# A change to a kernel

A Trainium2 kernel in raw Bass. Each change is traced through the code before it is run; then its result is given, and at the end why.

## The kernel

This version passes the check below. Parts that the changes do not touch are left out, as marked.

~~~python
from contextlib import ExitStack, contextmanager
import numpy as np
import concourse.bass as bass
from concourse import mybir
F32 = mybir.dt.float32
BF16 = mybir.dt.bfloat16
U32 = mybir.dt.uint32
I32 = mybir.dt.int32
ALU = mybir.AluOpType
ACT = mybir.ActivationFunctionType
X = mybir.AxisListType.X
B, N, D = 16, 65, 64
T = B * N
IPC = 4
CH = IPC * N
NC = T // CH
NEG = -1.0e30
@contextmanager
def stage(nc, tag, *signals):
    sems = {s: nc.alloc_semaphore(f"{tag}_{s}") for s in signals}
    with ExitStack() as stack:
        def sb(name, shape, dt=F32):
            return stack.enter_context(nc.sbuf_tensor(f"{tag}_{name}", shape, dt))
        def ps(name, shape, dt=F32):
            return stack.enter_context(nc.psum_tensor(f"{tag}_{name}", shape, dt))
        yield sems, sb, ps
    nc.clear_and_free_semaphores(list(sems.values()))
    nc.all_engine_barrier()
def wait_alone(engine, signal, value, passed):
# ... lines 30 to 43 stand in the diff
            @block.tensor
            def _(pe):
                if center:
                    for c in range(NC):
                        nc.tensor.matmul(mean_ps[:, c, 0:CH], ones[:, :], tok(src, c), start=True, stop=True).then_inc(s["mean"], 1)
                for c in range(NC):
                    pe.wait_ge(s["squared"], c + 1)
                    nc.tensor.matmul(var_ps[:, c, 0:CH], ones[:, :], tok(sq, c), start=True, stop=True).then_inc(s["var"], 1)
# ... lines 52 to 79 stand in the diff
                        if shift is not None:
                            nc.vector.tensor_scalar(tok(dst, c), tok(dst, c), gain, shift, ALU.mult, ALU.add).then_inc(s["gained"], 1)
                        else:
                            nc.vector.tensor_scalar(tok(dst, c), tok(dst, c), gain, None, ALU.mult).then_inc(s["gained"], 1)
def attention(nc, tag, x, h, wqk, wv, wo, ident, *, heads, hp, scale, bias=None, bo=None, keys=N,
              kv=None, rope=None, gate=None, over_queries=False):
    per = 128 // hp
    nb = heads // per
    nq = wqk.shape[1]
    banks = heads // 4
    PROJ = 5 * N
    img = lambda t, m: t[:, m * N:(m + 1) * N] if isinstance(m, int) else t[:, bass.ds(m * N, N)]
    imgs = lambda t, m: t[:, :, m * N:(m + 1) * N] if isinstance(m, int) else t[:, :, bass.ds(m * N, N)]
    with stage(nc, tag, "x_copied", "kv_copied", "pads", "qk_made", "qk_saved", "v_made", "v_saved", "scores", "masked", "maxed",
# ... lines 94 to 112 left out
        with nc.Block() as block:
# ... lines 114 to 201 left out
            def _(act):
                C = nc.scalar.copy
                def save_qk(m, u):
                    if rope is None:
                        act.wait_ge(s["qk_made"], m + 1)
                        made = psA[u][:, 0:nq * N].rearrange("p (j n) -> p j n", n=N)
                        if not spread_q:
                            C(qx[:, u, :, 0, :], made[:, 0:nb, :])
                        for r in range(per):
                            rows = slice(r * hp, (r + 1) * hp)
                            to = qx[rows, u, :, r, :] if spread_q else kx[rows, u, :, r, 0:N]
                            last = C(to, made[rows, nq - nb:nq, :])
                        last.then_inc(s["qk_saved"], 1)
                def save_v(m, u):
                    act.wait_ge(s["v_made"], m + 1)
                    if spread_q:
                        v_of = vt[:, u, :].rearrange("n (b r two d) -> n b r two d", b=banks, two=2, d=hp)
                        turned = psS[0:N, u, :, :].rearrange("n b (r two c) -> n b r two c", two=2, c=128)
# ... lines 220 to 296 left out
                        V.scalar_tensor_tensor(mine, made, bo, mine, ALU.add, ALU.add).then_inc(s["added"], 1)
                    else:
                        V.tensor_tensor(mine, made, mine, ALU.add).then_inc(s["added"], 1)
# ... lines 300 to 316 left out
def linear_attention(nc, tag, x, h, wq, wkv, wo, bo):
    H, dh, two, nb = 8, 64, 2, 4
    with stage(nc, tag, "wsum", "wmean", "wcentered", "x_copied", "q_made", "kv_made", "q_saved", "squared", "sums",
               "eps", "root", "inverted", "kv_saved", "dots", "dots_saved", "out", "out_saved", "projected", "added") as (s, sb, ps):
        wmean = sb("wmean", [D, 2, 2 * H])
        eps_col = sb("eps", [N, 1])
        xb = sb("xb", [D, two, N])
        q = sb("q", [128, two, nb, N])
        sq = sb("sq", [N, two, 2 * H, dh])
        kv = sb("kv", [N, two, 2 * H, dh])
# ... lines 327 to 332 left out
        steps = B // two
# ... lines 334 to 336 left out
            def _(pool):
                nc.gpsimd.memset(eps_col[:, :], 1e-5).then_inc(s["eps"], 1)
                nc.gpsimd.memset(dots[:, :, :, :], 0.0).then_inc(s["eps"], 1)
                with pool.Fori(0, steps) as i:
                    for u in range(two):
                        nc.gpsimd.tensor_copy(xb[:, u, :], img(x, i, u)).then_inc(s["x_copied"], 1)
                    pool.wait_ge(s["added"], i * two + two)
# ... lines 344 to 412 left out
                        nc.vector.scalar_tensor_tensor(img(h, i, u), psKV[u][0:D, 1, 0:N], bo, img(h, i, u), ALU.add, ALU.add).then_inc(s["added"], 1)
def top2(nc, tag, wT, ident, E, mode, x=None, gw=None, gb=None, scores=None):
    gated = scores is None
    with stage(nc, tag, "logits", "chain", "ones", "tri", "shifted", "exped", "weights", "turned", "saved") as (s, sb, ps):
# ... lines 417 to 428 left out
        with nc.Block() as block:
            @block.gpsimd
            def _(pool):
                nc.gpsimd.memset(tri[:, :, :], 1.0).then_inc(s["ones"], 1)
                pool.wait_ge(s["ones"], 1)
                nc.gpsimd.affine_select(out=tri[:, :, :], in_=tri[:, :, :], compare_op=ALU.is_ge, fill=0.0, base=-1,
                                        pattern=[[1, E], [-1, E]], channel_multiplier=0).then_inc(s["tri"], 1)
            @block.tensor
            def _(pe):
                if gated:
                    for b in range(B):
                        mm = nc.tensor.matmul(logits_ps[:, b, :], x[:, b * N:(b + 1) * N], gw, start=True, stop=True)
                    mm.then_inc(s["logits"], 1)
                pe.wait_ge(s["weights"], 1)
                for b in range(B):
                    mm = nc.tensor.transpose(wT_ps[:, b // IPC, (b % IPC) * N:(b % IPC + 1) * N], z[:, b, :], ident[0:N, 0:N])
                mm.then_inc(s["turned"], 1)
            @block.scalar
            def _(act):
                for n in range(n_exp):
                    act.wait_ge(s["shifted"], n + 1)
                    if mode != "share" and n == n_exp - 1:
                        nc.scalar.activation(z[:, :, :], z[:, :, :], ACT.Exp).then_inc(s["exped"], 1)
                    else:
                        nc.scalar.activation(g[:, :, :], g[:, :, :], ACT.Exp).then_inc(s["exped"], 1)
                act.wait_ge(s["turned"], 1)
                nc.scalar.activation(wT[:, :].rearrange("e (c t) -> e c t", c=NC), wT_ps[:, :, 0:CH], ACT.Copy).then_inc(s["saved"], 1)
            @block.vector
            def _(dve):
                links = [0]
                def link(ins):
                    links[0] += 1
                    ins.then_inc(s["chain"], 1)
                    dve.wait_ge(s["chain"], links[0])
# ... lines 463 to 486 left out
                else:
                    link(V.tensor_reduce(st[:, 0, :], g[:, :, :], X, ALU.max))
                    V.tensor_tensor(z[:, :, :], g[:, :, :], wide(st[:, 0, :]), ALU.subtract).then_inc(s["shifted"], 1)
                    dve.wait_ge(s["exped"], n_exp)
                    link(V.scalar_tensor_tensor(z[:, :, :], rank[:, :, :], 2.0, z[:, :, :], ALU.is_lt, ALU.mult))
# ... lines 492 to 497 stand in the diff
    M = len(W1)
    with stage(nc, tag, "first", "first_saved", "second", "second_saved", "weight", "weighted", "sum", "added") as (s, sb, ps):
        h1 = sb("h1", [128, 2, CH])
        h2 = sb("h2", [128, 2, CH])
        hw = sb("hw", [128, 2, CH])
# ... lines 503 to 510 left out
        with nc.Block() as block:
            @block.tensor
            def _(pe):
                def first(n):
# ... lines 515 to 519 left out
                    nc.tensor.matmul(p1[n % 2][0:n1[m], 0:CH], W1[m], chunk(x, i), start=True, stop=True).then_inc(s["first"], 1)
                def last(n):
# ... lines 522 to 529 left out
                    src = (hw[0:n2[m], gated(i, m) % 2, :] if m else h2[0:n2[m], n % 2, :])
# ... lines 531 to 548 left out
            def _(act):
                for n, (i, m) in enumerate(place):
                    act.wait_ge(s["first"], n + 1)
                    if n >= 2:
                        act.wait_ge(s["second"], n - 1)
                    nc.scalar.activation(h1[0:n1[m], n % 2, :], p1[n % 2][0:n1[m], 0:CH], ACT.Relu, bias=b1[m]).then_inc(s["first_saved"], 1)
                    act.wait_ge(s["second"], n + 1)
                    if n >= 2 and place[n - 2][1]:
                        act.wait_ge(s["weighted"], gated(*place[n - 2]))
                    nc.scalar.activation(h2[0:n2[m], n % 2, :], p2[n % 2][0:n2[m], 0:CH], ACT.Relu, bias=b2[m]).then_inc(s["second_saved"], 1)
            @block.vector
            def _(dve):
                for n, (i, m) in enumerate(place):
                    if m:
                        k = gated(i, m)
                        dve.wait_ge(s["second_saved"], n + 1)
                        dve.wait_ge(s["weight"], k)
                        nc.vector.tensor_tensor(hw[0:n2[m], k % 2, :], h2[0:n2[m], n % 2, :], pw[k % 2][0:n2[m], 0:CH], ALU.mult).then_inc(s["weighted"], 1)
                    if m == M - 1:
                        dve.wait_ge(s["sum"], i + 1)
                        nc.vector.scalar_tensor_tensor(chunk(h, i), acc[:, 0:CH], sb3, chunk(h, i), ALU.add, ALU.add).then_inc(s["added"], 1)
PK = 16
NKEY = 64
TT = 104
# ... lines 573 to 585 stand in the diff
        sim2 = sb("sim2", [TT, G2, NKEY])
        top = sb("top", [TT, G2, PK])
        topi = sb("topi", [TT, G2, PK], U32)
        topf = sb("topf", [TT, G2, PK])
# ... lines 590 to 600 left out
        count = sb("count", [TT, PK])
        own = sb("own", [128, H])
        idxT = sb("idxT", [128, T + TG], U32)
        spread = sb("spread", [128, T, H])
        idx = [sb(f"idx{a}", [128, HG], U32) for a in range(2)]
# ... lines 606 to 622 stand in the diff
                P.affine_select(out=own[:, :], in_=own[:, :], compare_op=ALU.is_ge, fill=0.0, base=0, pattern=[[-PK, H]], channel_multiplier=1).then_inc(s["iota_i"], 1)
                pool.wait_ge(s["iota_i"], 2)
                P.affine_select(out=own[:, :], in_=own[:, :], compare_op=ALU.is_ge, fill=0.0, base=PK - 1, pattern=[[PK, H]], channel_multiplier=-1).then_inc(s["consts"], 1)
                pool.wait_ge(s["consts"], 1)
                with pool.Fori(0, T // TG) as n:
                    for a in range(2):
                        wait_alone(pool, s["staged"], n * 2 + (a + 1), s["passed"])
                        for k in range(HG):
                            P.indirect_dma_start(out=got[a * HG + k][:, :], out_offset=None, in_=table,
                                                 in_offset=bass.IndirectOffsetOnAxis(ap=idx[a][:, k:k + 1], axis=0)).then_inc(s[f"gathered{a}"], 16)
            @block.tensor
            def _(pe):
                M = nc.tensor.matmul
                for j in range(4):
                    for c in range(NC):
                        if j * NC + c >= 4:
                            pe.wait_ge(s["q_saved"], j * NC + c - 3)
                        M(psQ[:, (j * NC + c) % 4, 0:CH], wq[:, j, :], chunk(x, c), start=True, stop=True).then_inc(s["q"], 1)
                pe.wait_ge(s["q_saved"], 4 * NC)
                def score(t):
                    pe.wait_ge(s["q_tile"], t + 1)
                    for f in range(G2):
                        r, j = f % 4, f // 4
                        mm = M(psS[:, r, j * NKEY:(j + 1) * NKEY], qb[32 * r:32 * r + 32, j, :], keys[32 * r:32 * r + 32, j, :], start=True, stop=True)
                    mm.then_inc(s["sim"], 1)
                def turn(t):
# ... lines 649 to 655 stand in the diff
                        for a in range(2):
                            pe.wait_ge(s[f"gathered{a}"], (t * rounds + g) * (16 * HG) + 16 * HG)
                            for k in range(HG):
# ... lines 659 to 672 stand in the diff
                C = lambda out, in_: nc.scalar.activation(out, in_, ACT.Copy)
                for j in range(4):
                    for c in range(NC):
                        n = j * NC + c
                        act.wait_ge(s["q"], n + 1)
                        C(chunk(qT[:, j, :], c), psQ[:, n % 4, 0:CH]).then_inc(s["q_saved"], 1)
                act.wait_ge(s["q_saved"], 4 * NC)
                def score(t):
                    C(qb[:, :, :], qT[:, :, bass.ds(t * TT, TT)]).then_inc(s["q_tile"], 1)
# ... lines 682 to 691 left out
                    wait_alone(act, s["index_saved"], tiles, s["passed"])
# ... lines 693 to 711 left out
            def _(dve):
                V = nc.vector
                dve.wait_ge(s["consts"], 1)
                def score(t):
                    links = [0]
                    def link(ins):
                        links[0] += 1
                        ins.then_inc(s["chain"], 1)
                        wait_alone(dve, s["chain"], t * LINKS + links[0], s["passed"])
# ... lines 721 to 752 left out
                    if not isinstance(t, int) or t:
                        dve.wait_ge(s["turned"], t)
                    link(V.scalar_tensor_tensor(row[:, :, :], half_i[:, 1, :, :], float(NKEY), half_i[:, 0, :, :], ALU.mult, ALU.add))
                    V.tensor_tensor(row[:, :, :], row[:, :, :], head0[:, :, :], ALU.add)
                    V.tensor_tensor(wt[:, :, :], best[:, :, :], best[:, :, 0:1].to_broadcast([TT, H, PK]), ALU.subtract).then_inc(s["shifted"], 1)
                    dve.wait_ge(s["exped"], t + 1)
                    link(V.tensor_reduce(st[:, 0, :], wt[:, :, :], X, ALU.add))
                    link(V.reciprocal(st[:, 1, :], st[:, 0, :]))
                    V.tensor_tensor(wt[:, :, :], wt[:, :, :], st[:, 1, :].unsqueeze(2).to_broadcast([TT, H, PK]), ALU.mult).then_inc(s["rows_ready"], 1)
                    dve.wait_ge(s["index_saved"], t + 1)
                    V.tensor_tensor(spread[:, bass.ds(t * TT, TT), :], psT[:, 1, 0:TT].unsqueeze(2).to_broadcast([128, TT, H]),
                                    own[:, :].unsqueeze(1).to_broadcast([128, TT, H]), ALU.mult).then_inc(s["spread"], 1)
# ... lines 765 to 773 stand in the diff
        with nc.Block() as block:
            @block.tensor
            def _(pe):
                for n in range(2 * NC):
                    if n >= 4:
                        pe.wait_ge(s["saved"], n - 3)
                    nc.tensor.matmul(made[n % 4][:, 0:CH], wg[:, n // NC, :], chunk(x, n % NC), start=True, stop=True).then_inc(s["made"], 1)
            @block.scalar
            def _(act):
                for n in range(2 * NC):
                    act.wait_ge(s["made"], n + 1)
                    nc.scalar.activation(chunk(gate[:, n // NC, :], n % NC), made[n % 4][:, 0:CH], ACT.Sigmoid, bias=bg[:, n // NC:n // NC + 1]).then_inc(s["saved"], 1)
            @block.vector
            def _(dve):
                nc.vector.tensor_tensor(h[:, :], h[:, :], x[:, :], ALU.add).then_inc(s["added"], 1)
# ... lines 789 to 835 left out
            def _(act):
                for n in range(len(place)):
                    act.wait_ge(s["up"], n + 1)
                    if n >= 2:
                        act.wait_ge(s["product"], n - 1)
                    nc.scalar.activation(act_sb[:, n % 2, :, :], p1[n % 2][:, :, 0:CH], ACT.Silu).then_inc(s["silu"], 1)
# ... lines 842 to 862 left out
                        V.tensor_tensor(chunk(h, i), chunk(h, i), acc[:, 0:CH], ALU.add).then_inc(s["added"], 1)
def gelu_experts(nc, tag, x, h, wT, pick, w1, b1, w2, b2, experts, hid):
    place = [(i, e) for i in range(NC) for e in range(experts)]
    with stage(nc, tag, "weight", "up", "gelu", "weighted", "sum", "added") as (s, sb, ps):
# ... lines 867 to 871 left out
        with nc.Block() as block:
# ... lines 873 to 894 left out
            def _(act):
                for n, (i, e) in enumerate(place):
                    act.wait_ge(s["up"], n + 1)
                    if n >= 2:
                        act.wait_ge(s["weighted"], n - 1)
                    nc.scalar.activation(act_sb[:, n % 2, :], p1[n % 2][:, 0:CH], ACT.Gelu, bias=b1[:, e:e + 1]).then_inc(s["gelu"], 1)
            @block.vector
            def _(dve):
                for n, (i, e) in enumerate(place):
                    dve.wait_ge(s["gelu"], n + 1)
                    dve.wait_ge(s["weight"], n + 1)
                    nc.vector.tensor_tensor(hw[:, n % 2, :], act_sb[:, n % 2, :], pw[n % 2][:, 0:CH], ALU.mult).then_inc(s["weighted"], 1)
# ... lines 907 to 978 stand in the diff
                        if t >= 2:
                            pe.wait_ge(s["added"], r * NT + (t - 1))
                        for c in range(NC):
                            for k in range(ROUND):
                                mm = M(psC[0:TT, t % 2, c, 0:CH], hot[:, 0, k, t * TT:(t + 1) * TT], hot[:, 1, k, c * CH:(c + 1) * CH],
                                       start=(k == 0), stop=(k == ROUND - 1))
                        mm.then_inc(s["counted"], 1)
                    pe.wait_ge(s["added"], r * NT + NT)
                with pe.Fori(0, ROUNDS) as r:
                    round_(r)
                pe.wait_ge(s["flag_int"], 1)
# ... lines 990 to 993 left out
                for t in range(NT):
                    pe.wait_ge(s["loops"], NT)
                    if t >= 2:
                        pe.wait_ge(s["made"], t - 1)
                    for o in range(NT):
                        mm = nc.tensor.transpose(psC[0:TT, t % 2, o // 4, (o % 4) * TT:(o % 4 + 1) * TT], countT[:, o, t * TT:(t + 1) * TT], ident[0:TT, 0:TT])
                    mm.then_inc(s["turned"], 1)
            @block.vector
            def _(dve):
                links = [0]
                def link(ins):
# ... lines 1005 to 1038 stand in the diff
                    wait_alone(dve, s["rchain"], r * RLINKS + n, s["passed"])
                def round_(r):
                    rlink(r, 1, V.max(top[:, :], key[:, :]))
                    V.match_replace(key[:, :], top[:, :], key[:, :], 0.0)
                    rlink(r, 2, V.tensor_copy(top_u[:, 0, :], top[:, :]))
# ... lines 1044 to 1047 left out
                    for k in range(ROUND):
                        V.tensor_scalar(hot[:, 0, k, :], place[:, :], top_f[:, 0, k:k + 1], None, ALU.is_equal)
                        last = V.tensor_scalar(hot[:, 1, k, :], place[:, :], top_f[:, 1, k:k + 1], None, ALU.is_equal)
                    last.then_inc(s["round_hot"], 1)
                    for t in range(NT):
                        dve.wait_ge(s["counted"], r * NT + (t + 1))
# ... lines 1054 to 1060 stand in the diff
                V.tensor_scalar(flag[:, :], flag[:, :], 1.0, None, ALU.min).then_inc(s["flag"], 1)
                dve.wait_ge(s["flag_int"], 1)
                left = dve.value_load(flag_i[0:1, 0:1], min_val=0, max_val=1)
# ... lines 1064 to 1071 stand in the diff
                    dve.wait_ge(s["turned"], t + 1)
                    for lo, hi in ((0, 8), (8, NT)):
                        last = V.tensor_scalar(absent[:, t, lo * TT:hi * TT].rearrange("p (c n) -> p c n", n=min(4, hi - lo) * TT),
                                               psC[0:TT, t % 2, lo // 4:(hi + 3) // 4, 0:min(4, hi - lo) * TT], 0.5, NEG, ALU.is_lt, ALU.mult)
                    last.then_inc(s["made"], 1)
            @block.scalar
            def _(act):
                act.wait_ge(s["flag"], 2)
                nc.scalar.activation(flag_i[:, :], flag[:, :], ACT.Copy).then_inc(s["flag_int"], 1)
def graph_scores(nc, tag, x, wgat, att, att_col, rows, ident, pick, countT, absent, scores):
    K, E = 4, 4
    W = 32
    two = 2
    with stage(nc, tag, "zeros", "ones", "sel", "made", "saved", "chain", "spread", "maxed", "parts", "turned", "turned_saved",
# ... lines 1086 to 1091 left out
        zero = sb("zero", [TT, CH])
# ... lines 1093 to 1095 left out
        M = sb("m", [TT, NT, K])
# ... lines 1097 to 1104 left out
        sq = sb("sq", [N, B, K * E])
        st = sb("st", [N, 4, B])
        den = sb("den", [N, B, K])
        eps_col = sb("eps", [N, 1])
        psA = ps("banks", [128, 2, NC, 512])
        by_chunk = lambda t: t.rearrange("p (c n) -> p c n", c=NC)
        V = nc.vector
        with nc.Block() as block:
# ... lines 1113 to 1215 left out
            def _(dve):
                links = [0]
                def link(ins):
                    links[0] += 1
                    ins.then_inc(s["chain"], 1)
                    dve.wait_ge(s["chain"], links[0])
# ... lines 1222 to 1224 left out
                made = psA[0:TT, 1, 0, 0:NT * K * E].rearrange("p (t k e) -> p t k e", k=K, e=E)
# ... lines 1226 to 1287 left out
def pool_tokens(nc, tag, x_dram, h, wq, wk, wv, wo, cols, cls, ident):
    H, L, G, R, PAIRS = 8, 64, 64, 4, B // 2
    IH = 2 * H
    with stage(nc, tag, "loaded_even", "loaded_odd", "ones", "masks", "summed", "sums", "regrouped", "meaned", "q_made", "q_saved", "spread", "qk_made", "qk_saved",
# ... lines 1292 to 1308 left out
        psC = ps("c", [128, 2, 512])
        psA = ps("ka", [128, 2, 512])
        psS = ps("s", [128, 2, 512])
        psT = [ps(f"t{p}", [128, 512]) for p in range(2)]
        V = nc.vector
# ... lines 1314 to 1326 left out
        with nc.Block() as block:
            @block.sync
            def _(sp):
                for n in range(PAIRS):
                    if n >= 2:
                        sp.wait_ge(s["regrouped"], (n - 1) * 8)
                    sp.dma_start(x[:, n % 2, :], x_dram[2 * n:2 * n + 2].rearrange("i d w h -> (i d) (w h)")).then_inc(s["loaded_odd" if n % 2 else "loaded_even"], 16)
# ... lines 1334 to 1417 left out
            def _(act):
# ... lines 1419 to 1431 left out
                def back(n, u):
                    act.wait_ge(s["p_turned"], n + 1)
                    for p in range(2):
                        half = slice(p * L, (p + 1) * L)
# ... lines 1436 to 1442 left out
            def _(dve):
                def mean(n, u):
# ... lines 1445 to 1471 left out
                def back(n, u):
# ... lines 1473 to 1479 left out
                    for i in range(2):
                        made = psC[i * 64:(i + 1) * 64, :, :].rearrange("d c (g i h) -> d i h (c g)", i=2, h=H)[:, i, :, :]
# ... lines 1482 to 1513 left out
                    P.tensor_scalar(alibi[:, head, :], alibi[:, head, :], 0.5 ** (head + 1) * 32.0 ** 0.5, None, ALU.mult).then_inc(s["chain"], 1)
# ... lines 1515 to 1523 left out
            def _(pool):
                nc.gpsimd.memset(window[:, :], NEG).then_inc(s["filled"], 1)
                pool.wait_ge(s["loaded"], 32)
                nc.gpsimd.tensor_scalar(window[:, :], window[:, :], 8.0 ** 0.5, None, ALU.mult).then_inc(s["scaled"], 1)
            @block.sync
            def _(sp):
                sp.wait_ge(s["filled"], 1)
                sp.dma_start(window[0:WS, 0:WS], toeplitz).then_inc(s["loaded"], 16)
                sp.dma_start(window[WS:N, WS:2 * WS], last).then_inc(s["loaded"], 16)
# ... lines 1533 to 1536 left out
            def _(sp):
                for to, source in pairs[0::2]:
                    sp.dma_start(to, source).then_inc(s["loaded"], 16)
                sp.wait_ge(s["loaded"], 16 * len(pairs))
            @block.scalar
            def _(act):
                for to, source in pairs[1::2]:
                    act.dma_start(to, source).then_inc(s["loaded"], 16)
def store(nc, h, out):
    with stage(nc, "store", "stored") as (s, sb, ps):
        with nc.Block() as block:
            @block.sync
            def _(sp):
                sp.dma_start(out, h[:, :]).then_inc(s["stored"], 16)
                sp.wait_ge(s["stored"], 16)
def weights(nc, stack, dram, *names):
    to = {n: stack.enter_context(nc.sbuf_tensor(f"w_{n}", list(dram[n].shape), F32)) for n in names}
    load(nc, "load_" + names[0], [(to[n][tuple(slice(None) for _ in dram[n].shape)], dram[n]) for n in names])
    return to
def tower(nc, dram, out):
    E = 4
    with stage(nc, "tower") as (_, sb, _ps), ExitStack() as stack:
        h, x = sb("h", [D, T]), sb("x", [D, T])
        ones, ident = sb("ones", [D, D]), sb("ident", [128, 128])
# ... lines 1561 to 1566 stand in the diff
            window_bias(nc, window, dram["a2_toeplitz"], dram["a2_last"])
            with ExitStack() as own:
                w = weights(nc, own, dram, "tok_wq", "tok_wk", "tok_wv", "tok_wo", "tok_cols", "cls")
                pool_tokens(nc, "tok", dram["x"], h, w["tok_wq"][:, :], w["tok_wk"][:, :], w["tok_wv"], w["tok_wo"], w["tok_cols"], w["cls"][:, 0:1], ident)
            w = weights(nc, early, dram, "a0_wq", "a0_wkv", "a0_wo", "a0_bo", "f0_gw", "f0_gb", "f0_sW1", "f0_sW2", "f0_sW3", "f0_sb",
# ... lines 1572 to 1581 left out
            layer_norm(nc, "a1_ln", h, x, ones)
            attention(nc, "a1", x, h, w["a1_wqk"], w["a1_wv"][:, :], w["a1_wo"], ident, heads=8, hp=32, scale=32.0 ** -0.5,
                      bias=alibi[:, :, :].rearrange("n (b r) c -> n b r c", r=4), bo=w["a1_bo"][:, 0:1])
        with ExitStack() as own:
# ... lines 1586 to 1592 stand in the diff
            w = weights(nc, own, dram, "a2_wqk", "a2_wv", "a2_wo", "a2_bo", "f2_wgat", "f2_att", "f2_att_col", "f2_rows", "f2_w1", "f2_b1", "f2_w2", "f2_b2")
            layer_norm(nc, "a2_ln", h, x, ones)
            attention(nc, "a2", x, h, w["a2_wqk"], w["a2_wv"][:, :], w["a2_wo"], ident, heads=8, hp=32, scale=8.0 ** -0.5, keys=128,
                      bo=w["a2_bo"][:, 0:1], bias=window[:, :].unsqueeze(1).unsqueeze(1).to_broadcast([N, 2, 4, 128]))
            layer_norm(nc, "f2_ln", h, x, ones)
            scores = own.enter_context(nc.sbuf_tensor("f2_scores", [N, B, E], F32))
# ... lines 1599 to 1605 stand in the diff
        with ExitStack() as own:
            w = weights(nc, own, dram, "a3_wqk", "a3_wv", "a3_wo", "a3_wg", "a3_bg", "a3_cols", "f3_wqk", "f3_wv", "f3_wo", "f3_rope", "f3_cols",
                        "f3_router", "f3_w1", "f3_w3", "f3_w2")
            xn = own.enter_context(nc.sbuf_tensor("xn", [D, T], F32))
# ... lines 1610 to 1617 left out
            attention(nc, "f3_att", xn, x, w["f3_wqk"], w["f3_wv"][:, :], w["f3_wo"], ident, heads=4, hp=32, scale=16.0 ** -0.5, rope=w["f3_rope"],
                      bias=causal[:, :].unsqueeze(1).unsqueeze(1).to_broadcast([N, 1, 4, N]))
# ... lines 1620 to 1633 left out
def lay_out(inputs):
# ... lines 1635 to 1646 left out
    sb = np.zeros((128, 3), np.float32)
# ... lines 1648 to 1655 left out
    keys, values = t("keys_table").reshape(8, 4096, D), t("values_table").reshape(8, 4096, D)
    table = np.empty((8, 4096, 2 * D), np.float32)
    table[0::2, :, :D], table[0::2, :, D:] = keys[0::2], values[0::2]
    table[1::2, :, :D], table[1::2, :, D:] = values[1::2], keys[1::2]
    out.update(f1_wqpk=t("Wq_pk").reshape(D, 4, 128), f1_keys=t("pk_keys").transpose(0, 2, 3, 1).reshape(4, 128, 64).transpose(1, 0, 2),
               f1_table=table.reshape(-1, 2 * D), f1_wq=t("Wq").reshape(D, 4, 128), f1_wo=t("Wo").reshape(4, 128, D).transpose(1, 0, 2))
    t = lambda n: g["L2_attn_" + n]
    w = t("w_qkv").T
    first, second = range(0, 4), range(4, 8)
# ... lines 1665 to 1671 left out
    out.update(f2_wgat=t("W_gat"), f2_att=np.broadcast_to(np.stack([t("att_src").reshape(16), t("att_dst").reshape(16)]), (TT, 2, 16)),
               f2_att_col=t("att_src").reshape(16, 1), f2_rows=np.broadcast_to(np.stack([t("b_gat"), t("ln_gamma"), t("ln_beta")]), (N, 3, 16)),
               f2_w1=t("W1").transpose(1, 0, 2), f2_b1=t("b1").T, f2_w2=t("W2").transpose(1, 0, 2), f2_b2=t("b2"),
               f2_src=t("edge_index")[0], f2_dst=t("edge_index")[1])
# ... lines 1676 to 1695 left out
def kernel(**inputs):
# ... lines 1697 to 1700 left out
    dram = {n[3:]: nc.dram_tensor(n, a.shape, mybir.dt.from_np(a.dtype), kind="ExternalInput").ap() for n, a in arrays.items()}
# ... lines 1702 to 1705 left out
~~~

## The check

Each version is built for the chip and then run in the instruction-level simulator with its race detector on. The run must end, and the outputs must be finite and agree with the reference within bounds. A version can fail by a data race, a semaphore race, a deadlock, NaN or inf, wrong values, a read of memory that it has not written, or a refusal by the build. The simulator fills memory that was never written with NaN and refuses most reads of bytes that still belong to an earlier tile.

## Change 1, to the kernel above

~~~diff
--- before.py
+++ after.py
@@ -30,14 +30,14 @@
     engine.wait_ge(signal, value)
     engine.sem_inc(passed, 1)
 def layer_norm(nc, tag, src, dst, ones, eps=1e-5, center=True, gain=None, shift=None):
-    with stage(nc, tag, "mean", "centered", "squared", "var", "std", "rstd", "normed", "gained", "eps") as (s, sb, ps):
+    with stage(nc, tag, "mean", "centered", "squared", "var", "std", "normed", "gained", "eps") as (s, sb, ps):
         mean_ps = ps("mean", [D, NC, 512]) if center else None
         var_ps = ps("var", [D, NC, 512])
         cent = sb("cent", [D, T])
         sq = sb("sq", [D, T])
-        rstd = sb("rstd", [D, T])
         std = sb("std", [D, T])
         eps_col = sb("eps", [D, 1])
+        unused = sb("unused", [D, 1])
         tok = lambda t, c: t[:, c * CH:(c + 1) * CH]
         base = cent if center else src
         with nc.Block() as block:
@@ -52,28 +52,24 @@
             @block.gpsimd
             def _(pool):
                 nc.gpsimd.memset(eps_col[:, :], eps).then_inc(s["eps"], 1)
+                for c in range(NC):
+                    pool.wait_ge(s["std"], c + 1)
+                    nc.gpsimd.tensor_tensor(tok(dst, c), tok(base, c), tok(std, c), ALU.divide).then_inc(s["normed"], 1)
             @block.scalar
             def _(act):
                 act.wait_ge(s["eps"], 1)
-                for c in range(NC):
-                    if center:
-                        act.wait_ge(s["centered"], c + 1)
-                    nc.scalar.activation(tok(sq, c), tok(base, c), ACT.Square).then_inc(s["squared"], 1)
+                nc.scalar.activation(unused[:, :], eps_col[:, :], ACT.Sqrt)
                 for c in range(NC):
                     act.wait_ge(s["var"], c + 1)
                     nc.scalar.activation(tok(std, c), var_ps[:, c, 0:CH], ACT.Sqrt, bias=eps_col[:, 0:1]).then_inc(s["std"], 1)
             @block.vector
             def _(dve):
-                if center:
-                    for c in range(NC):
+                for c in range(NC):
+                    if center:
                         dve.wait_ge(s["mean"], c + 1)
                         nc.vector.tensor_tensor(tok(cent, c), tok(src, c), mean_ps[:, c, 0:CH], ALU.subtract).then_inc(s["centered"], 1)
-                for c in range(NC):
-                    dve.wait_ge(s["std"], c + 1)
-                    nc.vector.reciprocal(tok(rstd, c), tok(std, c)).then_inc(s["rstd"], 1)
-                for c in range(NC):
-                    dve.wait_ge(s["rstd"], c + 1)
-                    nc.vector.tensor_tensor(tok(dst, c), tok(base, c), tok(rstd, c), ALU.mult).then_inc(s["normed"], 1)
+                        dve.wait_ge(s["centered"], c + 1)
+                    nc.vector.tensor_tensor(tok(sq, c), tok(base, c), tok(base, c), ALU.mult).then_inc(s["squared"], 1)
                 if gain is not None:
                     for c in range(NC):
                         dve.wait_ge(s["normed"], c + 1)
@@ -492,6 +488,10 @@
                     link(V.tensor_reduce(st[:, 0, :], z[:, :, :], X, ALU.add))
                 link(V.reciprocal(st[:, 1, :], st[:, 0, :]))
                 V.tensor_tensor(z[:, :, :], z[:, :, :], wide(st[:, 1, :]), ALU.mult).then_inc(s["weights"], 1)
+KEY = 2048
+LOW = 32
+HIGH = T // LOW + 1
+LC = 46
 def chunk(t, i):
     return t[:, i * CH:(i + 1) * CH]
 def relu_experts(nc, tag, x, h, wT, pick, W1, b1, W2, b2, W3, sb3, eb3):
@@ -573,13 +573,26 @@
 NT = T // TT
 TG = 8
 HG = TG // 2
-def product_keys(nc, tag, x, wq, keys, table, kv, ident):
+def product_keys(nc, tag, x, wq, keys, table, kv, ident, src_ap, dst_ap, key, hist):
     H, G2, SL = 8, 16, slice(None)
     LINKS = 21
     rounds = TT // TG
     early = 8
+    late = rounds - early
+    L = key.shape[1]
+    LP = (NT - 1) * late * LC
+    assert LP >= L
     with stage(nc, tag, "q", "q_saved", "iota_i", "consts", "q_tile", "sim", "sim_saved", "chain", "shifted", "exped", "rows_ready",
-               "turned", "index_saved", "spread", "staged", "gathered0", "gathered1", "weighed", "kv_saved", "passed") as (s, sb, ps):
+               "turned", "index_saved", "spread", "staged", "gathered0", "gathered1", "weighed", "kv_saved", "passed",
+               "edges_loaded", "digit_chain", "zero", "hot", "hot_used", "hist", "hist_saved") as (s, sb, ps):
+        src = sb("src", [128, L], I32)
+        dst = sb("dst", [128, L], I32)
+        srcf = sb("srcf", [128, L])
+        digits = sb("digits", [128, 2, LP], BF16)
+        hot_hi = sb("hot_hi", [128, LC, HIGH], BF16)
+        hot_lo = sb("hot_lo", [128, LC, LOW], BF16)
+        digit = sb("digit", [128, HIGH], BF16)
+        zero = sb("zero", [128, HIGH], BF16)
         qT = sb("qT", [128, 4, T])
         qb = sb("qb", [128, 4, TT])
         sim = sb("sim", [TT, G2, NKEY])
@@ -606,17 +619,24 @@
         got = [sb(f"got{n}", [128, 128]) for n in range(TG)]
         psQ = ps("s", [128, 4, 512])
         psS = psQ[0:TT, :, :]
-        psT = ps("t", [128, 2, 512])
+        psT = ps("t", [128, 2, 256])
+        psH = ps("h", [128, 512])[0:HIGH, 0:LOW]
         psG = [ps(f"g{a}", [128, 512]) for a in range(2)]
         full = [TT, H, PK, PK]
         with nc.Block() as block:
             def gather_at(t, g):
                 return t * TT + g * TG
+            @block.sync
+            def _(sp):
+                sp.dma_start(src[:, :], src_ap.rearrange("(p l) -> p l", p=128)).then_inc(s["edges_loaded"], 16)
+                sp.dma_start(dst[:, :], dst_ap.rearrange("(p l) -> p l", p=128)).then_inc(s["edges_loaded"], 16)
             @block.gpsimd
             def _(pool):
                 P = nc.gpsimd
                 P.iota(head0[:, :, :], [[NKEY * NKEY, H], [0, PK]], base=0, channel_multiplier=0, allow_small_or_imprecise_dtypes=True)
                 P.iota(count[:, :], [[1, PK]], base=0, channel_multiplier=0, allow_small_or_imprecise_dtypes=True)
+                P.iota(digit[:, :], [[1, HIGH]], base=0, channel_multiplier=0, allow_small_or_imprecise_dtypes=True)
+                P.memset(zero[:, :], 0.0).then_inc(s["zero"], 1)
                 P.memset(own[:, :], 1.0).then_inc(s["iota_i"], 1)
                 pool.wait_ge(s["iota_i"], 1)
                 P.memset(idxT[:, T:T + TG], 0)
@@ -649,7 +669,7 @@
                     pe.wait_ge(s["rows_ready"], t + 1)
                     nc.tensor.transpose(psT[:, 0, 0:TT], row[:, :, :].rearrange("n h k -> n (h k)"), ident[0:TT, 0:TT])
                     nc.tensor.transpose(psT[:, 1, 0:TT], wt[:, :, :].rearrange("n h k -> n (h k)"), ident[0:TT, 0:TT]).then_inc(s["turned"], 1)
-                def weigh(t, first, steps):
+                def weigh(t, first, steps, count_edges=False):
                     wait_alone(pe, s["spread"], t + 1, s["passed"])
                     with pe.Fori(0, steps) as k_:
                         g = k_ + first
@@ -659,14 +679,23 @@
                                 mm = M(psG[a][:, k * H:(k + 1) * H], got[a * HG + k][:, :],
                                        spread[:, bass.ds(gather_at(t, g) + (a * HG + k), 1), :].rearrange("p o h -> p (o h)"), start=True, stop=True)
                             mm.then_inc(s["weighed"], 1)
+                        if count_edges:
+                            pe.wait_ge(s["hot"], t * late + k_ + 1)
+                            for k in range(LC):
+                                mm = M(psH, hot_hi[:, k, :], hot_lo[:, k, :], start=False, stop=False, skip_group_check=True)
+                            mm.then_inc(s["hot_used"], 1)
                         pe.wait_ge(s["kv_saved"], (t * rounds + g) * 2 + 2)
+                pe.wait_ge(s["zero"], 1)
+                M(psH, zero[:, :], zero[:, 0:LOW], start=True, stop=False)
+                pe.sem_inc(s["hot_used"], 1)
                 score(0)
                 turn(0)
                 with pe.Fori(0, NT - 1) as t:
                     score(t + 1)
                     weigh(t, 0, early)
                     turn(t + 1)
-                    weigh(t, early, rounds - early)
+                    weigh(t, early, late, count_edges=True)
+                M(psH, zero[:, :], zero[:, 0:LOW], start=False, stop=True).then_inc(s["hist"], 1)
                 weigh(NT - 1, 0, rounds)
             @block.scalar
             def _(act):
@@ -765,9 +794,40 @@
                     assert links[0] <= LINKS, links
                     while links[0] < LINKS:
                         link(V.tensor_copy(st[:, 0, 0:1], st[:, 1, 0:1]))
+                def digits_and_keys():
+                    links = [0]
+                    def link(ins):
+                        links[0] += 1
+                        ins.then_inc(s["digit_chain"], 1)
+                        dve.wait_ge(s["digit_chain"], links[0])
+                    hi, lo = digits[:, 0, 0:L], digits[:, 1, 0:L]
+                    V.memset(digits[:, :, L:], 2.0 * LOW)
+                    dve.wait_ge(s["edges_loaded"], 32)
+                    link(V.tensor_copy(srcf[:, :], src[:, :]))
+                    link(V.tensor_copy(key[:, :], dst[:, :]))
+                    link(V.tensor_scalar(src[:, :], dst[:, :], 5, None, ALU.logical_shift_right))
+                    link(V.tensor_copy(hi, src[:, :]))
+                    link(V.tensor_scalar(src[:, :], dst[:, :], LOW - 1, None, ALU.bitwise_and))
+                    link(V.tensor_copy(lo, src[:, :]))
+                    true = src[:, :].bitcast(F32)
+                    link(V.tensor_scalar(true, srcf[:, :], float(T - 1), None, ALU.is_lt))
+                    link(V.scalar_tensor_tensor(lo, true, 2.0 * LOW, lo, ALU.mult, ALU.add))
+                    link(V.scalar_tensor_tensor(true, key[:, :], float(T), true, ALU.is_lt, ALU.mult))
+                    link(V.scalar_tensor_tensor(key[:, :], key[:, :], float(KEY), srcf[:, :], ALU.mult, ALU.add))
+                    link(V.scalar_tensor_tensor(key[:, :], key[:, :], 1.0, true, ALU.add, ALU.mult))
                 score(0)
+                digits_and_keys()
                 with dve.Fori(0, NT - 1) as t:
                     score(t + 1)
+                    with dve.Fori(0, late) as k:
+                        wait_alone(dve, s["hot_used"], t * late + k + 1, s["passed"])
+                        cols = lambda d: digits[:, d, bass.ds((t * late + k) * LC, LC)]
+                        for d, (to, n) in enumerate(((hot_hi, HIGH), (hot_lo, LOW))):
+                            last = V.tensor_tensor(to[:, :, :], cols(d).unsqueeze(2).to_broadcast([128, LC, n]),
+                                                   digit[:, 0:n].unsqueeze(1).to_broadcast([128, LC, n]), ALU.is_equal)
+                        last.then_inc(s["hot"], 1)
+                dve.wait_ge(s["hist"], 1)
+                V.tensor_copy(hist[:, :], psH).then_inc(s["hist_saved"], 1)
 def gate_values(nc, tag, x, h, wg, bg, gate):
     with stage(nc, tag, "made", "saved", "added") as (s, sb, ps):
         made = [ps(f"g{k}", [128, 512]) for k in range(4)]
@@ -907,72 +967,39 @@
                     if e == experts - 1:
                         dve.wait_ge(s["sum"], i + 1)
                         nc.vector.tensor_tensor(chunk(h, i), chunk(h, i), acc[:, 0:CH], ALU.add).then_inc(s["added"], 1)
-M_ALL = 16 * 1024
 ROUND = 8
 ROUNDS = 3
-def edge_counts(nc, tag, src_ap, dst_ap, ident, countT, absent):
-    E = src_ap.shape[0]
-    L = E // 128
-    LOW = 32
-    HIGH = T // LOW + 1
-    CK = 32
-    steps = L // (2 * CK)
-    KEY = 2048
-    with stage(nc, tag, "loaded", "chain", "iota", "hot", "hot_used", "zeros", "hist", "hist_saved", "hist_out", "hist_in", "rchain",
-               "round_hot", "counted", "added", "flag", "flag_int", "rounds_done", "loops", "turned", "made", "passed") as (s, sb, ps):
-        src = sb("src", [128, L], I32)
-        dst = sb("dst", [128, L], I32)
-        key = sb("key", [128, L])
-        srcf = sb("srcf", [128, L])
-        dig = sb("dig", [128, 2, L], BF16)
-        count = sb("count", [128, HIGH + 1], BF16)
-        hot_hi = sb("hot_hi", [128, 2, CK, HIGH], BF16)
-        hot_lo = sb("hot_lo", [128, 2, CK, LOW], BF16)
+def edge_counts(nc, tag, key, hist, ident, countT, absent):
+    L = key.shape[1]
+    with stage(nc, tag, "chain", "iota", "zeros", "hist_out", "hist_in", "rchain",
+               "round_hot", "counted", "added", "flag", "flag_int", "loops", "turned", "made", "passed") as (s, sb, ps):
         place = sb("place", [128, T])
-        zero = sb("zero", [128, T], BF16)
         hot = sb("hot", [128, 2, ROUND, T], BF16)
         top = sb("top", [128, ROUND])
         top_u = sb("top_u", [128, 3, ROUND], U32)
         top_f = sb("top_f", [128, 2, ROUND])
         flag = sb("flag", [128, 1])
         flag_i = sb("flag_i", [128, 1], I32)
-        hist = sb("hist", [HIGH, LOW])
         hist_dram = nc.dram_tensor(f"{tag}_hist_dram", (HIGH * LOW,), F32).ap()
         psC = ps("c", [128, 2, 4, 512])
-        psH = psC[0:HIGH, 0, 0, 0:LOW]
         V = nc.vector
         with nc.Block() as block:
             @block.sync
             def _(sp):
-                sp.dma_start(src[:, :], src_ap.rearrange("(p l) -> p l", p=128)).then_inc(s["loaded"], 16)
-                sp.dma_start(dst[:, :], dst_ap.rearrange("(p l) -> p l", p=128)).then_inc(s["loaded"], 16)
-                sp.wait_ge(s["hist_saved"], 1)
                 sp.dma_start(hist_dram.rearrange("(a b) -> a b", b=LOW), hist[:, :]).then_inc(s["hist_out"], 16)
                 sp.wait_ge(s["hist_out"], 16)
-                sp.wait_ge(s["rounds_done"], 1)
+                sp.wait_ge(s["zeros"], 1)
                 sp.dma_start(countT[TT - 1:TT, NT - 1, :], hist_dram[0:T].rearrange("(a n) -> a n", a=1)).then_inc(s["hist_in"], 16)
             @block.gpsimd
             def _(pool):
                 P = nc.gpsimd
-                P.iota(count[:, :], [[1, HIGH + 1]], base=0, channel_multiplier=0, allow_small_or_imprecise_dtypes=True)
                 P.iota(place[:, :], [[1, T]], base=0, channel_multiplier=0, allow_small_or_imprecise_dtypes=True).then_inc(s["iota"], 1)
-                P.memset(zero[:, :], 0.0).then_inc(s["zeros"], 1)
                 P.memset(countT[:, :, :], 0.0).then_inc(s["zeros"], 1)
                 pool.wait_ge(s["flag"], 1)
                 P.partition_all_reduce(flag[:, :], flag[:, :], 128, bass.bass_isa.ReduceOp.max).then_inc(s["flag"], 1)
             @block.tensor
             def _(pe):
                 M = nc.tensor.matmul
-                pe.wait_ge(s["zeros"], 1)
-                M(psH, zero[:, 0:HIGH], zero[:, 0:LOW], start=True, stop=False)
-                with pe.Fori(0, steps) as i:
-                    for a in range(2):
-                        pe.wait_ge(s["hot"], i * 2 + (a + 1))
-                        for k in range(CK):
-                            mm = M(psH, hot_hi[:, a, k, :], hot_lo[:, a, k, :], start=False, stop=False, skip_group_check=True)
-                        mm.then_inc(s["hot_used"], 1)
-                M(psH, zero[:, 0:HIGH], zero[:, 0:LOW], start=False, stop=True).then_inc(s["hist"], 1)
-                pe.wait_ge(s["hist_saved"], 1)
                 def round_(r):
                     pe.wait_ge(s["round_hot"], r + 1)
                     for t in range(NT):
@@ -1005,34 +1032,7 @@
                     links[0] += 1
                     ins.then_inc(s["chain"], 1)
                     dve.wait_ge(s["chain"], links[0])
-                dve.wait_ge(s["loaded"], 32)
                 dve.wait_ge(s["iota"], 1)
-                link(V.tensor_copy(srcf[:, :], src[:, :]))
-                link(V.tensor_copy(key[:, :], dst[:, :]))
-                link(V.tensor_scalar(src[:, :], dst[:, :], 5, None, ALU.logical_shift_right))
-                link(V.tensor_copy(dig[:, 0, :], src[:, :]))
-                link(V.tensor_scalar(src[:, :], dst[:, :], LOW - 1, None, ALU.bitwise_and))
-                link(V.tensor_copy(dig[:, 1, :], src[:, :]))
-                true = src[:, :].bitcast(F32)
-                link(V.tensor_scalar(true, srcf[:, :], float(T - 1), None, ALU.is_lt))
-                link(V.scalar_tensor_tensor(dig[:, 1, :], true, 2.0 * LOW, dig[:, 1, :], ALU.mult, ALU.add))
-                link(V.scalar_tensor_tensor(true, key[:, :], float(T), true, ALU.is_lt, ALU.mult))
-                link(V.scalar_tensor_tensor(key[:, :], key[:, :], float(KEY), srcf[:, :], ALU.mult, ALU.add))
-                link(V.scalar_tensor_tensor(key[:, :], key[:, :], 1.0, true, ALU.add, ALU.mult))
-                def hist_half(i, a):
-                    cols = lambda d: dig[:, d, bass.ds(i * (2 * CK) + a * CK, CK)]
-                    for d, (to, n) in enumerate(((hot_hi, HIGH), (hot_lo, LOW))):
-                        last = V.tensor_tensor(to[:, a, :, :], cols(d).unsqueeze(2).to_broadcast([128, CK, n]),
-                                               count[:, 0:n].unsqueeze(1).to_broadcast([128, CK, n]), ALU.is_equal)
-                    last.then_inc(s["hot"], 1)
-                hist_half(0, 0)
-                hist_half(0, 1)
-                with dve.Fori(0, steps - 1) as i:
-                    for a in range(2):
-                        dve.wait_ge(s["hot_used"], i * 2 + (a + 1))
-                        hist_half(i + 1, a)
-                dve.wait_ge(s["hist"], 1)
-                V.tensor_copy(hist[:, :], psH).then_inc(s["hist_saved"], 1)
                 RLINKS = 6
                 def rlink(r, n, ins):
                     ins.then_inc(s["rchain"], 1)
@@ -1054,7 +1054,8 @@
                         V.tensor_tensor(countT[:, t, :].rearrange("p (c n) -> p c n", c=NC), countT[:, t, :].rearrange("p (c n) -> p c n", c=NC),
                                         psC[0:TT, t % 2, :, 0:CH], ALU.add).then_inc(s["added"], 1)
                     rlink(r, 6, V.tensor_copy(top_u[:, 0, 0:1], top_u[:, 1, 0:1]))
-                dve.wait_ge(s["zeros"], 2)
+                dve.wait_ge(s["zeros"], 1)
+                dve.wait_ge(s["hist_in"], 16)
                 with dve.Fori(0, ROUNDS) as r:
                     round_(r)
                 link(V.tensor_reduce(flag[:, :], key[:, :], X, ALU.max))
@@ -1064,8 +1065,6 @@
                 with dve.If(left > 0):
                     with dve.Fori(ROUNDS, L // ROUND) as r:
                         round_(r)
-                V.tensor_copy(top[:, 0:1], flag[:, :]).then_inc(s["rounds_done"], 1)
-                dve.wait_ge(s["hist_in"], 16)
                 for t in range(NT):
                     V.tensor_tensor(countT[:, t, t * TT:(t + 1) * TT], countT[:, t, t * TT:(t + 1) * TT], ident[0:TT, 0:TT], ALU.add).then_inc(s["loops"], 1)
                 for t in range(NT):
@@ -1561,6 +1560,7 @@
         pick = sb("pick", [8, 8, 128])
         causal, window = sb("causal", [N, N]), sb("window", [N, 2 * 64])
         wT = sb("wt", [8, T])
+        key, hist = sb("key", [128, dram["f2_src"].shape[0] // 128]), sb("hist", [HIGH, LOW])
         with ExitStack() as early:
             alibi = early.enter_context(nc.sbuf_tensor("alibi", [N, 8, N], F32))
             constants(nc, ones, ident, pick, causal, alibi)
@@ -1586,7 +1586,7 @@
             w = weights(nc, own, dram, "f1_wqpk", "f1_keys", "f1_wq", "f1_wo")
             layer_norm(nc, "f1_ln", h, x, ones)
             kv = own.enter_context(nc.sbuf_tensor("f1_kv", [128, 8, T], F32))
-            product_keys(nc, "f1_keys", x, w["f1_wqpk"], w["f1_keys"], dram["f1_table"], kv, ident)
+            product_keys(nc, "f1_keys", x, w["f1_wqpk"], w["f1_keys"], dram["f1_table"], kv, ident, dram["f2_src"], dram["f2_dst"], key, hist)
             attention(nc, "f1", x, h, w["f1_wq"], None, w["f1_wo"], ident, heads=8, hp=64, scale=64.0 ** -0.5, kv=kv,
                       bias=causal[:, :].unsqueeze(1).unsqueeze(1).to_broadcast([N, 2, 4, N]))
         with ExitStack() as own:
@@ -1599,7 +1599,7 @@
             with ExitStack() as graph:
                 countT = graph.enter_context(nc.sbuf_tensor("f2_count", [TT, NT, T], F32))
                 absent = graph.enter_context(nc.sbuf_tensor("f2_absent", [TT, NT, T], F32))
-                edge_counts(nc, "f2_edges", dram["f2_src"], dram["f2_dst"], ident, countT, absent)
+                edge_counts(nc, "f2_edges", key, hist, ident, countT, absent)
                 graph_scores(nc, "f2_gat", x, w["f2_wgat"][:, :], w["f2_att"], w["f2_att_col"][:, 0:1], w["f2_rows"], ident, pick, countT, absent, scores)
             top2(nc, "f2_top", wT[0:E], ident, E, "softmax", scores=scores)
             gelu_experts(nc, "f2", x, h, wT[0:E], pick[0:E], w["f2_w1"], w["f2_b1"], w["f2_w2"], w["f2_b2"][:, :], E, 2 * D)
~~~

### Trace

1. Hunks in order.
   - `layer_norm`: `rstd` goes and `unused` comes. Square moves to Vector, and a divide on GpSimd increments `normed`.
   - Globals `KEY`, `LOW`, `HIGH`, `LC` are added.
   - `product_keys`: new tiles `src`, `dst`, `srcf`, `digits`, `hot_hi`, `hot_lo`, `digit`, `zero`. `psT` shrinks to [128,2,256] and `psH` is new. A sync block loads the edges. New semaphores include `zero`, `hot`, `hot_used`, `hist`.
   - PE: a histogram inside the late `weigh`. Vector: `digits_and_keys`, an inner loop and a copy to `hist`.
   - `edge_counts`: the histogram and key building leave, and the `hist_in` wait moves ahead of the rounds.
   - `tower`: `key` and `hist` are allocated and passed.

2. `layer_norm`, centered, c=0. Vector waits `mean`>=1, writes `cent`, waits `centered`>=1, then squares into `sq` and increments `squared`. PE waits `squared`>=1, ACT waits `var`>=1 and increments `std`, and Pool waits `std`>=1 before it reads `cent` and `std`. The last trip, c=3, uses value 4 throughout. Does Pool see `cent` complete? The path centered, squared, var, std closes that.

3. With `center` false, `base` is `src`, and Vector's squares need no preceding write. If `dst` were `src`, Pool would write chunk c only after the squares of chunk c finished, through `std`; chunks are disjoint. The gain code waits `normed` c+1, so it follows Pool's write. All Pool operands lie in SBUF. Each Q7 core handles its own 16 partitions, so the divide crosses none. The Trainium skill does not say whether that engine takes `divide`; this remains a small risk of refusal.

4. `unused` is written from `eps_col` after `eps`>=1 and is never read. `std` is at least sqrt(eps), so the division is finite. Vector reads mean bank c while PE fills bank c+1 or a `var` bank: distinct banks.

5. PSUM in `product_keys`: `psQ` takes 4 banks, `psT` 2*256*4 = 2048 bytes, one bank, `psH` one, `psG` two. That is 8, exactly the memory.

6. `psT` halves now share a bank. Can ACT and Vector, or PE and a reader, meet there? Vector's read of `psT[:, 1, ...]` follows `dve.wait_ge(s["index_saved"], t + 1)`, the signal of ACT's index save. PE's `turn(t+1)` comes after `weigh(t, 0, early)`, whose first line waits `spread` t+1, incremented by that Vector read. Thus PE, ACT, Vector, PE is a chain. The second transpose clears bits of the bank but no data, and neither accumulates. ACT's own read line is left out; its printed signal fits this order.

7. `psH` accumulation. The zero matmul with `start=True` covers 33 partitions by 32 columns. Later ones use `start=False`. As the Trainium skill's PSUM page puts it, the opening flag clears bits only in its own bank and quadrants; no other group uses that bank. Sums therefore add. Stationary [128,33] and moving [128,32] match `psH`.

8. Handshake on `hot_hi`/`hot_lo`, with late = 13-8 = 5. PE `sem_inc` makes `hot_used` 1. Vector batch 0 waits 1, writes, `hot`=1. PE waits 1, runs 46 matmuls, `hot_used`=2. Batch 1 waits 2. At t=4, k=2: Vector waits 23, reached after batch 21 was consumed; PE waits `hot`>=23, reached by batch 22. At t=8, k=4: Vector waits 45, PE waits 45. Can a different increment satisfy value 1? A matmul increment needs `hot`>=1 first, which needs the `sem_inc`. For 2, both are required. Matmuls complete in order, so the increment on the last protects all reads.

9. `digit` and `zero`: Pool writes both, the memset incrementing `zero`. PE waits it before the zero matmul. Vector begins with `dve.wait_ge(s["consts"], 1)`, whose increment is later on Pool, and the pool output lanes of iota and memset are the same cores in FIFO order. Both are therefore written before use.

10. Deadlock? Vector at trip t runs `score(t+1)`, needing PE's `turn(t+1)` before its `index_saved` wait of t+2. PE reaches it after the early `weigh(t)`, which needs only `spread` t+1 from the previous score, gathers and saves. Vector then produces five batches as PE consumes five in the late part. PE needs no later Vector score there. ACT's late saves depend on `weighed`, incremented ahead of the `hot` wait. PE finishes trip 8, runs the closing zero matmul, and `hist`=1 releases Vector's copy. No cycle appears.

11. Digit columns. LP = 9*5*46 = 2070. The length of the edge arrays is not printed; the assertion guards it, and the old loop wanted a multiple of 64, such as 2048. The last slice starts at 44*46 = 2024 and ends at 2070. The tail holds 64.0, outside digits 0..32, so it contributes nothing. If L were 2048, the tail would be 22 columns. The memset precedes the first `link` on Vector, whose completion is waited on.

12. `digits_and_keys` waits `edges_loaded`>=32, the full count of both DMAs, so no partial count misleads. Its eleven operations are the former ones in the former order, each waited on. Bf16 holds 64+31 and the digits 0..32 exactly.

13. `edge_counts`. `hist` has all 33x32 entries written before the stage ends; `hist_saved` has no waiter, but the stage exit runs an all-engine barrier before SP reads it. SP then waits `hist_out`>=16 and `zeros`>=1 before filling row 1039. Pool's single memset now gives `zeros`=1, matching both waits.

14. Does moving the row ahead of the rounds change values? Formerly the DMA overwrote row 1039; now rounds add to it. Keys with source 1039 are zeroed by `true`, and valid ones carry source+1 of at most 1039. A zero key with one subtracted matches no place. The decode at 1044 to 1047 is left out, so this cannot be fully closed. Real keys cannot name row 1039 under the source+1 encoding, and a dummy matching 1039 would be odd.

15. Removed waits include `loaded`, `hist_saved` on PE and SP, and `rounds_done`. PE's first `psC` write now has no earlier user in the stage. The identity add to `countT` follows `rlink(r, 6, ...)`, whose wait comes after the round's adds, so its inputs are complete. Vector's `hist_in`>=16 precedes every add, so DMA and adds cannot overlap.

16. Space: taking L = 2048, new stage tiles cost 3*8192+8280+3036+2944+132 = 38968 bytes plus 8320 persistent. With printed neighbours (`kv` 33280, `spread` 33280, `qT` 16640 and others), roughly 176000 of about 212992 is visible. Hidden tiles prevent a total.

17. No race, stale read or cycle was found. The riskiest new access is the reuse of the single `hot_hi`/`hot_lo` buffer, closed by `wait_alone(dve, s["hot_used"], t * late + k + 1, s["passed"])`. Remaining doubt lies in SBUF space, the Pool divide and the hidden decode. The forecast is a pass.

Verdict before the run: it passes the check (chance of passing: 82 in 100).

### Result

The version was refused by the build.

~~~text
AssertionError: tensor_tensor on nc.gpsimd: divide with in0 dt.float32, in1 dt.float32 and out dt.float32 has no Pool-engine datapath: with a floating-point out the Pool engine runs only pow, or add, subtract and mult on floating-point inputs (neuron-cc: NCC_IBIR766 "the Pool engine only supports pow/add/subtract/mult for float TensorTensor", or NCC_IXCG966 / NCC_IXCG083 when in0 is a 32- or 64-bit integer); use nc.vector.tensor_tensor
  line 1703, in kernel: tower(nc, dram, out)
  line 1573, in tower: layer_norm(nc, "a0_ln", h, x, ones)
  line 52, in layer_norm: @block.gpsimd
  line 57, in _: nc.gpsimd.tensor_tensor(tok(dst, c), tok(base, c), tok(std, c), ALU.divide).then_inc(s["normed"], 1)
~~~

## Trying a fix

Step 3 left open whether Pool takes `divide`; the message settles it. Line 57 of `layer_norm`, added by the change, asks `nc.gpsimd.tensor_tensor` for `ALU.divide` with both inputs and the output float32, and Pool has only pow, add, subtract and mult there. Line 1573 is merely the first caller, `a0_ln`. No other Pool divide is printed. The repair must supply the quotient from supported operations. `nc.vector.tensor_tensor`, which the message names, takes the normalisation off Pool. Vector can instead invert `std` in place after `std` reaches c+1 and increment a semaphore `rstd`; Pool then waits for it and multiplies. The `rstd` tile stays removed, while its signal returns for this handover.

~~~diff
--- before.py
+++ after.py
@@ -31,5 +31,5 @@
     engine.sem_inc(passed, 1)
 def layer_norm(nc, tag, src, dst, ones, eps=1e-5, center=True, gain=None, shift=None):
-    with stage(nc, tag, "mean", "centered", "squared", "var", "std", "normed", "gained", "eps") as (s, sb, ps):
+    with stage(nc, tag, "mean", "centered", "squared", "var", "std", "rstd", "normed", "gained", "eps") as (s, sb, ps):
         mean_ps = ps("mean", [D, NC, 512]) if center else None
         var_ps = ps("var", [D, NC, 512])
@@ -54,6 +54,6 @@
                 nc.gpsimd.memset(eps_col[:, :], eps).then_inc(s["eps"], 1)
                 for c in range(NC):
-                    pool.wait_ge(s["std"], c + 1)
-                    nc.gpsimd.tensor_tensor(tok(dst, c), tok(base, c), tok(std, c), ALU.divide).then_inc(s["normed"], 1)
+                    pool.wait_ge(s["rstd"], c + 1)
+                    nc.gpsimd.tensor_tensor(tok(dst, c), tok(base, c), tok(std, c), ALU.mult).then_inc(s["normed"], 1)
             @block.scalar
             def _(act):
@@ -71,4 +71,7 @@
                         dve.wait_ge(s["centered"], c + 1)
                     nc.vector.tensor_tensor(tok(sq, c), tok(base, c), tok(base, c), ALU.mult).then_inc(s["squared"], 1)
+                for c in range(NC):
+                    dve.wait_ge(s["std"], c + 1)
+                    nc.vector.reciprocal(tok(std, c), tok(std, c)).then_inc(s["rstd"], 1)
                 if gain is not None:
                     for c in range(NC):
~~~

Float32 mult is on Pool's list, and reciprocal was used here before, so this refusal goes. Each chunk passes from ACT through `std` to Vector and through `rstd` to Pool; `cent` is ordered by the same chain. All squares precede the reciprocals, so PE and ACT can always proceed. One semaphore and no tile is added. The build stopped before `product_keys`, so SBUF space or another fault there may have been hidden. That is the main doubt. Chance of passing: 85 in 100.

The patched version passed the check.

The run confirms that the refusal is gone and that no second fault lay behind it for the check; the patched version was not run on a chip. The patch cures the fault. It gives up the single divide: Vector inverts `std` again and each chunk takes one more handover before Pool multiplies. The multiply stays on Pool, and the tile `rstd` stays removed. A Vector divide was not run, so it is not proven.

## Why change 1 failed

The deciding rule is the builder's list for Pool: it goes by the ALU operation together with the dtypes, so operands in SBUF and partitions kept within one core do not make an operation legal. `sb` defaults to `dt=F32`, so in the refused call `a0_ln` the inputs `cent` and `std` and the output `x` are all float32, and the floating-point rule applies. Before the change the norm used `reciprocal` and `ALU.mult`, both on Vector, and Pool only filled `eps_col`.

On a chip. The build refuses this version, so no program exists and nothing reaches a chip.

The trace in hindsight. Step 3 reached the faulty instruction and let it go: "this remains a small risk of refusal." It checked operand memory and partition ownership, then gave the question of the operation a low weight without any support. Step 17 listed "the Pool divide" among remaining doubts yet forecast a pass.

The printed code gave grounds for more doubt. The old norm had `reciprocal` and `ALU.mult` on Vector, no other printed Pool line is a `tensor_tensor`, and no other printed line uses `ALU.divide`. The operation, the engine and the float32 default of `sb` were all visible; only the builder's rule was not, and once it is known it applies directly.

The recounts hold: 8 PSUM banks, `LP` = 2070, `hot_used` 23 at t=4, k=2 and 45 at t=8, k=4, and 38968 bytes of new stage tiles if L is 2048, which is not printed. The patched version keeps the histogram, the `psT` sharing and the earlier `hist_in` wait, so the doubts about space and the hidden decode did not come true in the check.

To carry over. When a change moves an elementwise operation to GpSimd, check the ALU operation together with the input and output dtypes against what Pool accepts: for a `tensor_tensor` with a floating-point output the message allows pow, or add, subtract and mult on floating-point inputs, so a divide is refused.
